# A change to a kernel

A Trainium2 kernel in raw Bass. Each change is traced through the code before it is run; then its result is given, and at the end why.

## The inputs

From the reference program:

~~~python
kernel_name = 'mk_decoder_preln_d1_seqx_r8_14fb7f'
~~~

The reference program's inputs, by name, type and shape:

~~~text
x: float32 [8, 128, 256]
ctx_2048: float32 [8, 128, 256]
mask_Bx1x2048_fk1: float32 [8, 1, 256]
L0_attn_w_qkv: float32 [768, 256]
L0_attn_w_out: float32 [256, 256]
L0_attn_w_c1: float32 [64, 256]
L0_attn_w_c2: float32 [1, 64]
L0_xattn_Wq: float32 [128, 128]
L0_xattn_bq: float32 [128]
L0_xattn_Wk: float32 [128, 128]
L0_xattn_bk: float32 [128]
L0_xattn_Wv: float32 [128, 128]
L0_xattn_bv: float32 [128]
L0_ffn_expert_bias: float32 [8]
L0_ffn_gate_w: float32 [8, 256]
L0_ffn_w1: float32 [8, 128, 256]
L0_ffn_w2: float32 [8, 256, 128]
L0_ffn_w3: float32 [8, 128, 256]
L0_ffn_sw1: float32 [128, 256]
L0_ffn_sw2: float32 [256, 128]
L0_ffn_sw3: float32 [128, 256]
~~~

## The kernel

This version passes the check below. Parts that the changes do not touch are left out, as marked.

~~~python
from contextlib import ExitStack
import concourse.bass as bass
from concourse import mybir
import numpy as np
F32 = mybir.dt.float32
BF16 = mybir.dt.bfloat16
ALU = mybir.AluOpType
ACT = mybir.ActivationFunctionType
AX = mybir.AxisListType
P = 128
B, D = 8, 256
PAIRS = B // 2
H = 16
HD1, HD2 = D // H, P // H
E = 8
# ... lines 16 to 18 left out
MASKED = -1.0e30
EPS = 1e-5
# ... lines 21 to 31 stand in the diff
def columns(batches):
    return slice(P * batches.start, P * batches.stop)
# ... lines 34 to 36 left out
def banks_of(batches):
    if batches == FIRST:
        return Banks((A0, A1), B0, F1)
    if batches == SECOND:
# ... lines 41 to 47 stand in the diff
def wait(engine, sem, count):
    if not (isinstance(count, int) and count == 0):
        engine.wait_ge(sem, count)
class Chain:
    def __init__(self, engine, sem, links):
        self.engine, self.sem, self.links = engine, sem, links
    def start(self, turn):
        self.base, self.n = turn * self.links, 0
    def link(self, instruction):
        instruction.then_inc(self.sem, 1)
        self.n += 1
        self.engine.wait_ge(self.sem, self.base + self.n)
    def end(self):
        assert self.n == self.links, self.n
def decoder(nc, x, ctx_in, mask, wqkv, wout, wq, wk, wv, bq, bk, bv, ebias, gate, w13, w2,
            cos, sin, keep_qk, keep_kq, ident, lower, out):
    with ExitStack() as stack:
        def sb(name, shape, dt=F32):
            return stack.enter_context(nc.sbuf_tensor(name, shape, dt))
        def sem(name):
            return stack.enter_context(nc.semaphore(name))
        ps = stack.enter_context(nc.psum_tensor("ps", [P, 8, 512], F32))
# ... lines 70 to 102 left out
        stack1 = [sb(f"stack1_{n}", [P, H, D], BF16) for n in "qk"]
        v1 = sb("v1", [P, 2, H, 32])
        max1 = sb("max1", [P, 2, H])
        mrest1 = sb("mrest1", [P, 2, H])
        mparts1 = sb("mparts1", [P, 2, P], BF16)
        mT1 = sb("mT1", [3 * H, D], BF16)
# ... lines 109 to 113 left out
        m_bc = sb("m_bc", [P, 2, D])
        m_bcs = sb("m_bcs", [P, 2, D])
# ... lines 116 to 128 stand in the diff
        o2s = sb("o2s", [P, 2, D])
        ez = sb("ez", [P, 2, E])
# ... lines 131 to 138 left out
        mrow_q = g_bc[0:B, 0:6, :].bitcast(BF16).rearrange("b e (u t) -> b (e u) t", u=2)
        mrow_k = prob[0:B, 4:7, :].bitcast(BF16).rearrange("b e (u t) -> b (e u) t", u=4)
        u13 = sb("u13", [P, 2, 2, D])
        m_all, m_pen, m_r = u13[0:B, 0, 0], u13[0:B, 0, 1], u13[0:B, 1]
        tanh_u = sb("tanh_u", [P, 2, D])
        u_times_u3 = sb("u_times_u3", [P, 2, D])
        hT = sb("hT", [P, 2, D])
        d_stack1 = nc.dram_tensor("d_stack1", [2, SLOTS, P, 2, D], BF16).ap()
# ... lines 147 to 153 stand in the diff
        ld_keep = sem("ld_keep")
        ld_rest = sem("ld_rest")
# ... lines 156 to 158 left out
        mall_ld = sem("mall_ld")
        small_fills = sem("small_fills")
        fills1 = sem("fills1")
        fills2 = sem("fills2")
        consts = sem("consts")
        mrow_chain = sem("mrow_chain")
        mrow_st = sem("mrow_st")
# ... lines 166 to 185 left out
        mparts1_ready = sem("mparts1_ready")
# ... lines 187 to 204 left out
        qk2_done = sem("qk2_done")
        v2t_ready = sem("v2t_ready")
        v2_ready = sem("v2_ready")
        high2 = sem("high2")
        rest2_ready = sem("rest2_ready")
# ... lines 210 to 216 stand in the diff
        mparts2_ready = sem("mparts2_ready")
        mT2_ps = sem("mT2_ps")
        mT2_sb = sem("mT2_sb")
        mrow2_ld = [sem(f"mrow2_ld{a}") for a in range(2)]
# ... lines 221 to 243 left out
        h_ready = sem("h_ready")
        down = sem("down")
# ... lines 246 to 252 stand in the diff
            engine.wait_ge(rope_done, 2 * j + 2)
            isa.tensor_tensor(qk1[:], qk1[:], parts1[:, 0], ALU.subtract).then_inc(rest1_ready, 1)
            engine.wait_ge(mid1, j + 1)
            engine.wait_ge(rest1_ready, j + 1)
            isa.tensor_tensor(parts1[:, 2], qk1[:], parts1[:, 1], ALU.subtract).then_inc(parts1_ready, 1)
        @block.sync
        def _(sp):
            def load_x(j):
                sp.dma_start(x_in[:], x[bass.ds(2 * j, 2)].rearrange("a s d -> s a d")).then_inc(x_ld, 16)
            def load_ctx(i):
                sp.dma_start(ctx_sb[:], ctx_in[bass.ds(2 * i, 2)].rearrange("a s d -> s a d")).then_inc(ctx_ld, 16)
# ... lines 264 to 269 left out
            def self_part(j, c):
                sp.wait_ge((high1, mid1)[c], j + 1)
                for n in range(2):
                    slots = HOLDS[n][c]
                    k = len(range(*slots.indices(SLOTS)))
                    sp.dma_start(d_stack1[n, slots].rearrange("c p t s -> p c (t s)"),
                                 parts1[:, c, n:n + 1, :].broadcast_to([P, k, 2 * D])).then_inc(parts1_st, 16)
# ... lines 277 to 290 left out
            def self_max(j):
                sp.wait_ge(mT1_sb, j + 1)
                sp.dma_start(stack1[0][MAX_ROW:B_ROWS], mT1[:]).then_inc(mrow1_ld, 16)
# ... lines 294 to 297 left out
            def self_out_load(j, a):
                cols = slice(P * a, P * (a + 1))
                sp.wait_ge(o1_st[a], 16 * (j + 1))
                for k in range(KT):
                    half = d_o1[8 * k:8 * k + 8, :, cols]
                    sp.dma_start(o1d[:, k, cols], half[:, 0:HD1, :]).then_inc(o1_ld[a], 16)
                    sp.dma_start(o1s[:, k, cols], half[:, HD1:2 * HD1, :]).then_inc(o1_ld[a], 16)
            def self_out(j):
                for a in range(2):
# ... lines 307 to 341 stand in the diff
                sp.wait_ge(o2_st, 16 * (2 * i + a + 1))
                sp.dma_start(o2d[:, a, :], d_o2[a, :, 0:HD2, :]).then_inc(o2_ld[a], 16)
                sp.dma_start(o2s[:, a, :], d_o2[a, :, HD2:2 * HD2, :]).then_inc(o2_ld[a], 16)
            def body(i, has_self, has_experts):
# ... lines 346 to 372 left out
            def store(i):
                sp.wait_ge(x3_ready, i + 1)
                sp.dma_start(out[bass.ds(2 * i, 2)].rearrange("a s d -> s a d"), x2[:]).then_inc(out_st, 16)
            def store_batch(turn, a):
                sp.wait_ge(x3_ready, turn + 1)
                sp.dma_start(out[2 * (PAIRS - 1) + a], x2[:, a, :]).then_inc(out_st, 16)
# ... lines 379 to 388 left out
            self_stacks(0)
            sp.dma_start(wout_sb[:], wout.rearrange("(k p) n -> p k n", p=P)).then_inc(ld_rest, 16)
# ... lines 391 to 402 stand in the diff
            body(PAIRS - 1, False, True)
            store_batch(TURN0, 0)
            store_batch(TURN1, 1)
            sp.wait_ge(out_st, 16 * (PAIRS + 1))
        @block.tensor
        def _(pe):
            def self_turn(j):
                pe.wait_ge(xn1_ready, j + 1)
                wait(pe, x1_ready, j)
                for k in range(KT):
                    for a in range(2):
                        mm = pe.transpose(ps[:, F0, D * k + P * a:D * k + P * (a + 1)],
                                          xn1[:, a, P * k:P * (k + 1)], id_f[:])
                mm.then_inc(xT1_ps, 1)
            def self_project(j, n):
# ... lines 418 to 420 left out
                for t in range(2):
                    for k in range(KT):
                        mm = pe.matmul(ps[:, (F1, F0)[n], D * t:D * (t + 1)],
                                       wqkv_sb[:, k, D * n + P * t:D * n + P * (t + 1)], xn1T[:, k, :],
                                       start=(k == 0), stop=(k == KT - 1))
                mm.then_inc(proj1, 1)
            def self_project_v(j):
# ... lines 428 to 430 left out
                for a in range(2):
                    for k in range(KT):
                        mm = pe.matmul(ps[:, F1, D * a:D * (a + 1)], xn1T[:, k, P * a:P * (a + 1)],
                                       wqkv_sb[:, k, 2 * D:3 * D], start=(k == 0), stop=(k == KT - 1))
                mm.then_inc(proj1, 1)
            def self_max_scores(j, chunks):
                for c in chunks:
                    a, h0 = c // 4, 4 * (c % 4)
                    if c == 0:
                        pe.wait_ge(stack1_ld, N_STACK1 * (j + 1))
# ... lines 441 to 445 left out
                    bank = ps[:, (F0, F1)[c % 2], :]
                    pe.matmul(bank, id_b[:], keep_sb[:, 0].rearrange("p g s -> p (g s)"), start=True, stop=False,
                              skip_group_check=True)
                    for n in range(4):
                        cols = slice(P * a, P * (a + 1))
                        mm = pe.matmul(bank[:, P * n:P * (n + 1)], stack1[0][0:A_ROWS, h0 + n, cols],
                                       stack1[1][0:A_ROWS, h0 + n, cols], start=False, stop=(n == 3),
                                       skip_group_check=True)
                    mm.then_inc(scores_a1, 1)
            def self_turn_max(j):
                pe.wait_ge(mparts1_ready, j + 1)
                mT = ps[:, F0, :].bitcast(BF16)
                for a in range(2):
                    mm = pe.transpose(mT[:, P * a:P * (a + 1)], mparts1[:, a], id_b[:])
                mm.then_inc(mT1_ps, 1)
            def self_exp_scores(j, c):
# ... lines 462 to 467 left out
                bank = ps[:, SELF_BANKS[c % 4], :]
                pe.matmul(bank, id_b[:], keep_sb[:, 1].rearrange("p g s -> p (g s)"), start=True, stop=False,
                          skip_group_check=True)
                for n in range(4):
                    cols = slice(P * a, P * (a + 1))
                    mm = pe.matmul(bank[:, P * n:P * (n + 1)], stack1[1][0:B_ROWS, h0 + n, cols],
                                   stack1[0][0:B_ROWS, h0 + n, cols], start=False, stop=(n == 3),
                                   skip_group_check=True)
                mm.then_inc(scores_b1, 1)
            def self_values(j, c):
# ... lines 478 to 481 left out
                for n in range(4):
                    mm = pe.matmul(ps[32 * n:32 * n + 32, F1, P * g:P * (g + 1)], v1[:, a, 4 * g + n, :],
                                   prob[:, c, P * n:P * (n + 1)], start=True, stop=True)
                mm.then_inc(values1, 1)
# ... lines 486 to 490 left out
            def self_project_out(j, a):
                pe.wait_ge(attn_ready, 2 * j + a + 1)
                for k in range(KT):
                    mm = pe.matmul(ps[:, F0, D * a:D * (a + 1)], attnT[:, k, P * a:P * (a + 1)],
                                   wout_sb[:, k, :], start=(k == 0), stop=(k == KT - 1))
                mm.then_inc(oproj, 1)
            def cross_project_context(i):
                pe.wait_ge(ctx_ld, 16 * (i + 1))
                wait(pe, mT2_sb, 2 * i)
                wait(pe, exp2, 32 * i)
                for a in range(2):
                    pe.matmul(ps[:, A0 + a, D:2 * D], wx_sb[:, 1, :], ctx_sb[:, a, :], start=True, stop=True)
                for n in range(4):
                    mm = pe.matmul(ps[:, B0, P * n:P * (n + 1)], ctx_sb[:, n // 2, P * (n % 2):P * (n % 2 + 1)],
                                   wx_sb[:, 2, :], start=True, stop=True)
                mm.then_inc(ctx_proj, 1)
            def cross_project(i):
                pe.wait_ge(xn2_ready, i + 1)
# ... lines 509 to 530 stand in the diff
                if a == 0:
                    wait(pe, o2_sb, 2 * i)
                mT = ps[:, (PV, A0)[a], :].bitcast(BF16)
                for t in range(2):
                    mm = pe.transpose(mT[:, P * t:P * (t + 1)], mparts2[:, a, t], id_b[:])
# ... lines 536 to 550 stand in the diff
                    pe.wait_ge(exp2, 32 * i + 16 * a + 4 * g + 4)
                    if g == 0:
                        pe.wait_ge(v2_ready, i + 1)
                        if a == 0:
                            pe.wait_ge(mT2_sb, 2 * i + 1)
                        else:
                            pe.wait_ge(o2_sb, 2 * i + 1)
                for n in range(4):
                    h = 4 * g + n
                    mm = pe.matmul(ps[32 * n:32 * n + 32, PV + g // 2, D * (g % 2):D * (g % 2 + 1)],
                                   v2[:, 2 * a + t, h, :], prob[:, h % 8, D * t:D * (t + 1)],
                                   start=(t == 0), stop=(t == 1))
                if t == 1:
                    mm.then_inc(values2, 1)
# ... lines 565 to 569 left out
            def experts_prepare(i, batches=BOTH, has_self=False):
                bank, rows = banks_of(batches), range(batches.start, batches.stop)
                pe.wait_ge(xn3_ready, i + 1)
                for k in range(KT):
                    for a in rows:
                        mm = pe.transpose(ps[:, bank.up[0], D * k + P * a:D * k + P * (a + 1)],
                                          xn3[:, a, P * k:P * (k + 1)], id_f[:])
                mm.then_inc(xT3_ps, 1)
# ... lines 578 to 580 left out
                for a in rows:
                    for k in range(KT):
                        mm = pe.matmul(ps[:, bank.down, E * a:E * (a + 1)], xn3T[:, k, P * a:P * (a + 1)],
                                       gate_sb[:, k, :], start=(k == 0), stop=(k == KT - 1))
                mm.then_inc(logits, 1)
            def expert_up(i, n, batches=BOTH):
# ... lines 587 to 589 left out
                for w in range(2):
                    for k in range(KT):
                        mm = pe.matmul(ps[:, banks_of(batches).up[n % 2], D * w + cols.start:D * w + cols.stop],
                                       w13_sb[:, e, k, w, :], xn3T[:, k, cols], start=(k == 0), stop=(k == KT - 1))
                mm.then_inc(up, 1)
            def experts_gates(i, q, batches=BOTH):
# ... lines 596 to 599 left out
                for n in range(2):
                    for a in range(batches.start, batches.stop):
                        e = 2 * q + n
                        mm = pe.matmul(ps[:, banks_of(batches).gates, D * n + P * a:D * n + P * (a + 1)],
                                       gates[:, a, e:e + 1].broadcast_to([P, P]), id_f[:], start=True, stop=True)
                mm.then_inc(g_ps, 1)
            def expert_down(i, n, batches=BOTH):
                e = ORDER[n]
                pe.wait_ge(h_ready, 9 * i + n + 1)
                for a in range(batches.start, batches.stop):
                    mm = pe.matmul(ps[:, banks_of(batches).down, D * a:D * (a + 1)], hT[:, n % 2, P * a:P * (a + 1)],
                                   w2_sb[:, e, :], start=(n == 0 and a == batches.start), stop=(n == E),
                                   skip_group_check=True)
                mm.then_inc(down, 1)
# ... lines 614 to 629 left out
            def body(i, has_self, has_experts):
                j = i + 1
                cross_project(i)
                if has_experts:
                    experts_rest(i - 1, has_self=has_self)
                elif has_self:
# ... lines 636 to 642 stand in the diff
                        if step < 2:
# ... lines 644 to 659 stand in the diff
                if has_self:
                    self_max_scores(j, range(1))
                for n, (scores, values) in enumerate((((0, 3), (0, 2)), ((1, 0), (0, 3)), ((1, 1), None))):
# ... lines 663 to 710 left out
        def _(act):
            def self_tokens(j):
                act.wait_ge(xT1_ps, j + 1)
                act.copy(xn1T[:].rearrange("p k s -> p (k s)"), ps[:, F0, :]).then_inc(xT1_sb, 1)
            def self_split(j):
                act.wait_ge(rope_done, 2 * j + 2)
                act.copy(parts1[:, 0], qk1[:]).then_inc(high1, 1)
# ... lines 718 to 720 left out
                act.copy(v1[:, :, :, 0:HD1], ps[:, F1, :].rearrange("p (a h d) -> p a h d", a=2, h=H)
                         ).then_inc(v1_ready, 1)
                act.wait_ge(rest1_ready, j + 1)
                act.copy(parts1[:, 1], qk1[:]).then_inc(mid1, 1)
            def self_turn_max(j):
                act.wait_ge(mT1_ps, j + 1)
                act.copy(mT1[:], ps[0:3 * H, F0, :].bitcast(BF16)[:, 0:D]).then_inc(mT1_sb, 1)
            def self_exponential(j, c):
# ... lines 729 to 735 stand in the diff
                               scale=float(HD1) ** -0.5).then_inc(exp1, 1)
            def self_out(j, a):
                act.wait_ge(values1, 8 * j + 4 * a + 4)
                wait(act, o1_st[a], 16 * j)
                act.copy(o1[:, :, P * a:P * (a + 1)], ps[:, F1, :].rearrange("p (g s) -> p g s", g=4)
# ... lines 741 to 747 stand in the diff
                    act.wait_ge(scores_b2, 32 * i + u + 1)
                    if u < 8:
                        wait(act, values2, 8 * i)
                    elif h % 4 == 0:
                        act.wait_ge(values2, 8 * i + u // 4 - 1)
                    act.activation(prob[:, h % 8, :], ps[:, B0 + h % 2, :], ACT.Exp).then_inc(exp2, 1)
# ... lines 754 to 758 left out
            def cross_high(i):
                act.wait_ge(qk2_done, 2 * i + 2)
                for a in range(2):
                    ins = act.copy(parts2[:, 0, :, a], qk2[:, a])
                ins.then_inc(high2, 1)
            def cross_mid(i):
# ... lines 765 to 767 left out
                ins.then_inc(mid2, 1)
# ... lines 769 to 798 left out
            def residual_base(i):
                act.wait_ge(x1_ready, i + 1)
                wait(act, out_st, 16 * i)
                act.copy(x2[:], x1[:]).then_inc(x2_based, 1)
# ... lines 803 to 837 left out
                    tanh_up(i, 0)
            act.dma_start(cos_sb[:], cos).then_inc(ld_tables, 16)
# ... lines 840 to 846 stand in the diff
            act.dma_start(bqk_sb[:, 0:1], bq).then_inc(ld_rest, 16)
            act.dma_start(bqk_sb[:, 1:2], bk).then_inc(ld_rest, 16)
            act.dma_start(bv_sb[:], bv.broadcast_to([P, P])).then_inc(ld_rest, 16)
            act.dma_start(ebias_sb[:], ebias.broadcast_to([P, E])).then_inc(ld_rest, 16)
            act.dma_start(gate_sb[:], gate.rearrange("(k p) n -> p k n", p=P)).then_inc(ld_rest, 16)
            act.dma_start(lower_sb[:].rearrange("p e f -> p (e f)"), lower.broadcast_to([P, E * E])).then_inc(ld_rest, 16)
# ... lines 853 to 871 left out
        def _(pool):
            nc.gpsimd.memset(minus_half[:], -0.5).then_inc(small_fills, 1)
            def inverse_deviation(which, turn):
                pool.wait_ge(var_ready[which], turn + 1)
                nc.gpsimd.tensor_tensor(rstd[:], var_eps[:], minus_half[:], ALU.pow).then_inc(rstd_ready[which], 1)
            def self_sine(j):
                for n in range(2):
                    pool.wait_ge(rope_read, 2 * j + n + 1)
                    part = swapped[:, n, :].rearrange("p (g s) -> p g s", g=4)
                    nc.gpsimd.tensor_tensor(part, part, sin_sb[:].rearrange("p (o s) -> p o s", o=1)
                                            .broadcast_to([P, 4, P]), ALU.mult).then_inc(sin_done, 1)
            def cross_mask_values(i):
                pool.wait_ge(v2t_ready, i + 1)
# ... lines 885 to 920 left out
            nc.gpsimd.memset(mparts1[:], 0.0).then_inc(fills1, 1)
            pool.wait_ge(fills1, 2)
            nc.gpsimd.memset(stack1[1][MAX_ROW:P], 1.0).then_inc(fills1, 1)
            pool.wait_ge(fills1, 3)
            pool.wait_ge(ld_tables, 32)
# ... lines 926 to 938 stand in the diff
            body(PAIRS - 1, False, True)
# ... lines 940 to 946 left out
        def _(dve):
            v = nc.vector
            ln = [Chain(dve, s, 2) for s in (ln1_chain, ln2_chain, ln3_chain)]
            def layer_norm(which, turn, src, xn, ready, batches=BOTH):
                chain = ln[which]
# ... lines 952 to 958 left out
                chain.link(ins)
                v.tensor_scalar(var_eps[:, batches], moments[:, batches, 1:2], EPS, None, ALU.add).then_inc(var_ready[which], 1)
                dve.wait_ge(rstd_ready[which], turn + 1)
                for a in range(batches.start, batches.stop):
                    ins = v.tensor_scalar(xn[:, a, :], src[:, a, :], moments[:, a, 0:1], rstd[:, a, :],
                                          ALU.subtract, ALU.mult)
                ins.then_inc(ready, 1)
                chain.end()
# ... lines 967 to 973 stand in the diff
                for n, src in enumerate((m_pen, m_all)):
                    part = [mrow_q[:, 3 * n + c, :] for c in range(3)]
                    mrow.link(v.tensor_copy(part[0], src[:]))
                    mrow.link(v.tensor_tensor(m_r[:, n, :], src[:], part[0], ALU.subtract))
                    mrow.link(v.tensor_copy(part[1], m_r[:, n, :]))
                    if n == 0:
                        mrow.link(v.tensor_tensor(part[2], m_r[:, n, :], part[1], ALU.subtract))
                v.tensor_tensor(mrow_q[:, 5, :], m_r[:, 1, :], mrow_q[:, 4, :], ALU.subtract).then_inc(mrow_chain, 1)
                mrow.n += 1
                dve.wait_ge(mrow_chain, mrow.n)
                for r in (2, 3):
                    v.tensor_copy(mrow_q[:, 3 * r:3 * r + 3, :], mrow_q[:, 3:6, :])
                for c in range(3):
                    src = mrow_q[:, c:c + 1, :]
                    ins = v.tensor_copy(mrow_k[:, 3 + 3 * c:6 + 3 * c, :], src.broadcast_to([B, 3, D]))
                assert mrow.n == 10
# ... lines 990 to 1002 stand in the diff
                wait(dve, xT1_ps, j)
                layer_norm(0, j, x_in, xn1, xn1_ready)
            def self_rope(j, n):
                dve.wait_ge(proj1, 3 * j + n + 1)
                v.tensor_tensor(qk1[:, n, :].rearrange("p (g s) -> p g s", g=4),
                                ps[:, (F1, F0)[n], :].rearrange("p (g s) -> p g s", g=4),
                                cos_sb[:].rearrange("p (o s) -> p o s", o=1).broadcast_to([P, 4, P]), ALU.mult)
                v.stream_shuffle(swapped[:, n, :], ps[:, (F1, F0)[n], :], [lane ^ H for lane in range(32)]
# ... lines 1011 to 1015 left out
            def self_max(j):
                for c in range(8):
                    a, h0 = c // 4, 4 * (c % 4)
                    dve.wait_ge(scores_a1, 8 * j + c + 1)
# ... lines 1020 to 1026 stand in the diff
                v.reciprocal(o1s[:, :, cols], o1s[:, :, cols]).then_inc(o1_inverse, 1)
                dve.wait_ge(o1_inverse, 2 * j + a + 1)
                v.tensor_tensor(attnT[:, :, cols], o1d[:, :, cols], o1s[:, :, cols], ALU.mult).then_inc(attn_ready, 1)
# ... lines 1030 to 1039 left out
            def cross_bias(i):
                dve.wait_ge(mbc_ld, 48 * (i + 1))
                v.tensor_scalar(m_bcs[:], m_bc[:], float(HD2) ** -0.5, None, ALU.mult).then_inc(mbcs_ready, 1)
# ... lines 1043 to 1045 left out
                for a in range(2):
                    v.scalar_tensor_tensor(qk2[:, a, 0, :], ps[:, A0 + a, 0:D], bqk_sb[:, 0:1], m_bcs[:, a, :],
                                           ALU.add, ALU.mult)
                    v.scalar_tensor_tensor(qk2[:, a, 1, :], ps[:, A0 + a, D:2 * D], bqk_sb[:, 1:2], m_bc[:, a, :],
                                           ALU.add, ALU.mult).then_inc(qk2_done, 1)
            def cross_value_bias(i):
                dve.wait_ge(ctx_proj, i + 1)
                wait(dve, v2_ready, i)
                v.tensor_tensor(v2t[:], ps[:, B0, :].rearrange("p (n c) -> p n c", n=4),
                                bv_sb[:].rearrange("p (o c) -> p o c", o=1).broadcast_to([P, 4, P]), ALU.add
                                ).then_inc(v2t_ready, 1)
            def cross_rest(i):
                dve.wait_ge(high2, i + 1)
                for a in range(2):
                    ins = v.tensor_tensor(qk2[:, a], qk2[:, a], parts2[:, 0, :, a], ALU.subtract)
                ins.then_inc(rest2_ready, 1)
            def cross_low(i):
                dve.wait_ge(mid2, i + 1)
                dve.wait_ge(rest2_ready, i + 1)
                for a in range(2):
# ... lines 1066 to 1078 stand in the diff
                dve.wait_ge(o2_ld[a], 32 * (i + 1))
                x2c.link(v.reciprocal(o2s[:, a, :], o2s[:, a, :]))
                x2c.link(v.tensor_tensor(o2d[:, a, :], o2d[:, a, :], o2s[:, a, :], ALU.mult))
                x2c.link(v.tensor_tensor(o2d[:, a, :], o2d[:, a, :], m_bc[:, a, :], ALU.mult))
# ... lines 1083 to 1086 left out
            def experts_norm(i, batches=BOTH):
                dve.wait_ge(x2_ready, 2 * PAIRS if batches == SECOND else 2 * i + batches.stop)
# ... lines 1089 to 1104 left out
            def hidden(i, n, batches=BOTH):
# ... lines 1106 to 1110 left out
                v.scalar_tensor_tensor(hT[:, n % 2, cols], tanh_u[:, n % 2, cols], 1.0, u_times_u3[:, n % 2, cols],
                                       ALU.add, ALU.mult).then_inc(h_ready, 1)
# ... lines 1113 to 1133 left out
            def experts_rest(i, first, batches=BOTH, meanwhile=None):
# ... lines 1135 to 1146 left out
                v.scalar_tensor_tensor(x2[:, batches], ps[:, banks_of(batches).down, :]
                                       .rearrange("p (a d) -> p a d", a=2)[:, batches], 0.5,
                                       x2[:, batches], ALU.mult, ALU.add).then_inc(x3_ready, 1)
            def body(i, has_self, has_experts):
# ... lines 1151 to 1156 left out
                if has_experts:
                    hidden(f, 0)
                cross_rest(i)
                if has_experts:
                    read_up(f, 2)
                    hidden(f, 1)
                cross_low(i)
# ... lines 1164 to 1170 stand in the diff
                            self_rope_sum(j, step - 1)
                else:
                    self_norm(j)
                    for n in range(2):
# ... lines 1175 to 1183 stand in the diff
                cross_out(i, 0)
                if has_self:
# ... lines 1186 to 1208 left out
            for a in range(2):
                self_normalise(0, a)
# ... lines 1211 to 1217 stand in the diff
            body(PAIRS - 1, False, True)
            experts_norm(TURN0, FIRST)
            experts_route(TURN0, FIRST)
            for turn, batches in ((TURN0, FIRST), (TURN1, SECOND)):
                read_up(turn, 0, batches)
                experts_rest(turn, 1, batches)
def _tables():
    inv = 1.0 / 10000.0 ** (np.arange(0, HD1, 2, dtype=np.float32) / HD1)
# ... lines 1226 to 1231 left out
    lower = (np.arange(E)[None, :] < np.arange(E)[:, None]).astype(np.float32).reshape(1, E * E)
    return cos, sin, keep, np.ascontiguousarray(keep.T), np.eye(P, dtype=np.float32), lower
def kernel(**inputs):
    import concourse.bacc as _bacc
    from concourse.bass_utils import run_bass_kernel_spmd as _run
    get = {k: np.asarray(v) for k, v in inputs.items()}
    depth, head = np.arange(HD1)[:, None], np.arange(H)[None, :]
# ... lines 1239 to 1245 stand in the diff
    w13 = np.stack([w1, w3]).reshape(2, E + 1, P, KT, P).transpose(4, 1, 3, 0, 2)
    arrays = {
        "x": get["x"], "ctx": get["ctx_2048"], "mask": get["mask_Bx1x2048_fk1"],
        "wqkv": wqkv[rows].T, "wout": get["L0_attn_w_out"].T,
        "wq": get["L0_xattn_Wq"][cross].T, "wk": get["L0_xattn_Wk"][cross].T, "wv": get["L0_xattn_Wv"].T,
        "bq": get["L0_xattn_bq"][cross][:, None], "bk": get["L0_xattn_bk"][cross][:, None],
# ... lines 1252 to 1265 left out
~~~

## The check

Each version is built for the chip and then run in the instruction-level simulator with its race detector on. The run must end, and the outputs must be finite and agree with the reference within bounds. A version can fail by a data race, a semaphore race, a deadlock, NaN or inf, wrong values, a read of memory that it has not written, or a refusal by the build. The simulator fills memory that was never written with NaN and refuses most reads of bytes that still belong to an earlier tile. The race detector takes semaphore waits and drains, with what follows from them, as order. Queue order serves between TensorE's matmuls and transposes, except in the row-tile case below; on another engine it does not order a compute instruction's write after an earlier compute instruction's read, whatever the distance. It also counts as data races, when nothing orders them, two engines on one PSUM bank and 32-partition quadrant, reads included; two matmuls from different row tiles of one tiling mode into one bank and quadrant; and two Pool instructions in which different Q7 cores both read or both write the same 16 partitions, the cores being counted from each operand's start partition. A wait on an engine's compute instruction covers its earlier compute instructions. Most reads of SBUF or PSUM bytes last written under another tensor's name are refused, padding included.

## Change 1, to the kernel above

~~~diff
--- before.py
+++ after.py
@@ -21,11 +21,19 @@
 SLOTS = 6
 HOLDS = ((slice(0, 3), slice(3, 5)),
          (slice(1, 6, 2), slice(2, 5, 2)))
+HOLDS2 = ((slice(0, 3), slice(3, 5), slice(5, 6)),
+          (slice(1, 6, 2), slice(2, 5, 2), slice(0, 1)))
 LOW = (5, 0)
 UPPER = (slice(0, 5), slice(1, 6))
 MASK_ROW, MASK_ROWS = SLOTS * HD2, 12
 MAX_ROW = 96
 A_ROWS, B_ROWS = MAX_ROW, MAX_ROW + 3
+HALF = P // 2
+U = H // 2
+MAX_ROW2 = MASK_ROW + MASK_ROWS
+A_ROWS2, B_ROWS2 = MAX_ROW2, MAX_ROW2 + 3
+A_TURNS = U + H
+ONES_BF16 = float(np.full(2, 0x3F80, np.uint16).view(np.float32)[0])
 A0, A1, B0, B1, PV, F0, F1 = 0, 1, 2, 3, 4, 6, 7
 BOTH, FIRST, SECOND = slice(0, 2), slice(0, 1), slice(1, 2)
 TURN0, TURN1 = PAIRS - 1, PAIRS
@@ -41,7 +49,7 @@
         return Banks((B1, PV), PV + 1, F0)
     return Banks((PV, B1), PV + 1, F1)
 SELF_BANKS = (F0, A1, B0, B1)
-A_BANKS = ((A0, A1, B0, B1), (A0, A1))
+WIDE_BANKS, NARROW_BANKS = (A0, B0), (A0, A1)
 NORM_AT = 5
 SECOND_AT = 2
 ORDER = (E,) + tuple(range(E))
@@ -116,13 +124,13 @@
         m_col = sb("m_col", [P, 2, 2])
         qk2 = sb("qk2", [P, 2, 2, D])
         parts2 = sb("parts2", [P, 3, 2, 2, D], BF16)
-        stack2 = [[sb(f"stack2_{a}{n}", [P, H, D], BF16) for n in "qk"] for a in range(2)]
+        stack2 = [sb(f"stack2_{n}", [P, U, 2, D], BF16) for n in "qk"]
         v2t = sb("v2t", [P, 4, P])
         v2 = sb("v2", [P, 4, H, 32])
         max2 = sb("max2", [P, 2, 2, H])
         mrest2 = sb("mrest2", [P, 2, 2, H])
         mparts2 = sb("mparts2", [P, 2, 2, P], BF16)
-        mT2 = sb("mT2", [3 * H, 2, D], BF16)
+        mT2 = sb("mT2", [P, 2, D], BF16)
         prob = sb("prob", [P, 8, 512])
         o2 = sb("o2", [P, 4, D])
         o2d = sb("o2d", [P, 2, D])
@@ -147,7 +155,7 @@
         d_stack2 = nc.dram_tensor("d_stack2", [2, SLOTS, P, 2, D], BF16).ap()
         d_o1 = nc.dram_tensor("d_o1", [H, 32, D], F32).ap()
         d_o2 = nc.dram_tensor("d_o2", [2, H, 32, D], F32).ap()
-        d_mrow = nc.dram_tensor("d_mrow", [2, B, MASK_ROWS, D], BF16).ap()
+        d_mrow = nc.dram_tensor("d_mrow", [2, PAIRS, MASK_ROWS, 2, D], BF16).ap()
         ld_ident = sem("ld_ident")
         ld_qkv = [sem(f"ld_qkv{n}") for n in range(3)]
         ld_tables = sem("ld_tables")
@@ -210,7 +218,7 @@
         mid2 = sem("mid2")
         parts2_ready = sem("parts2_ready")
         parts2_st = sem("parts2_st")
-        stack2_ld = [sem(f"stack2_ld{a}") for a in range(2)]
+        stack2_ld = sem("stack2_ld")
         scores_a2 = sem("scores_a2")
         max2_done = sem("max2_done")
         mp2_chain = sem("mp2_chain")
@@ -246,7 +254,7 @@
         x3_ready = sem("x3_ready")
         out_st = sem("out_st")
         block = stack.enter_context(nc.Block())
-        N_STACK1, N_STACK2 = 16 * 8, 16 * 6
+        N_STACK1, N_STACK2 = 16 * 8, 16 * 8
         REST = 12
         def self_parts(engine, isa, j):
             engine.wait_ge(high1, j + 1)
@@ -307,35 +315,38 @@
                     self_out_store(j, a)
                 for a in range(2):
                     self_out_load(j, a)
+            def cross_part(i, c):
+                for n in range(2):
+                    slots = HOLDS2[n][c]
+                    k = len(range(*slots.indices(SLOTS)))
+                    sp.dma_start(d_stack2[n, slots].rearrange("c p a t -> p c (a t)"),
+                                 parts2[:, c, n:n + 1].rearrange("p n a t -> p n (a t)")
+                                 .broadcast_to([P, k, 2 * D])).then_inc(parts2_st, 16)
             def cross_stacks(i):
-                for c, done in enumerate((high2, mid2)):
-                    sp.wait_ge(done, i + 1)
+                sp.wait_ge(high2, i + 1)
+                cross_part(i, 0)
+                sp.wait_ge(mid2, i + 1)
+                cross_part(i, 1)
+                sp.wait_ge(parts2_ready, i + 1)
+                cross_part(i, 2)
+                sp.wait_ge(parts2_st, 96 * (i + 1))
+                for half in range(2):
                     for n in range(2):
-                        slots = HOLDS[n][c]
-                        k = len(range(*slots.indices(SLOTS)))
-                        sp.dma_start(d_stack2[n, slots].rearrange("c p a t -> p c (a t)"),
-                                     parts2[:, c, n:n + 1].rearrange("p n a t -> p n (a t)")
-                                     .broadcast_to([P, k, 2 * D])).then_inc(parts2_st, 16)
-                sp.wait_ge(parts2_ready, i + 1)
-                for a in range(2):
+                        sp.dma_start(stack2[n][HALF * half:HALF * half + MASK_ROW].rearrange("r u a t -> r (u a t)"),
+                                     d_stack2[n].rearrange("c (d j u) a t -> (c d) j (u a t)", j=2, u=U)[:, half, :]
+                                     ).then_inc(stack2_ld, 16)
+            def cross_mask_rows(i):
+                for half in range(2):
                     for n in range(2):
-                        sp.dma_start(stack2[a][n][HD2 * LOW[n]:HD2 * (LOW[n] + 1)], parts2[:, 2, n, a, :]
-                                     ).then_inc(stack2_ld[a], 16)
-                sp.wait_ge(parts2_st, 64 * (i + 1))
-                for a in range(2):
-                    for n in range(2):
-                        sp.dma_start(stack2[a][n][HD2 * UPPER[n].start:HD2 * UPPER[n].stop],
-                                     d_stack2[n, UPPER[n], :, a].rearrange("c (d h) t -> (c d) h t", h=H)
-                                     ).then_inc(stack2_ld[a], 16)
-            def cross_mask_rows(i):
-                for a in range(2):
-                    for n in range(2):
-                        rows = d_mrow[n, bass.ds(2 * i + a, 1)].rearrange("a r (o t) -> (a r) o t", o=1)
-                        sp.dma_start(stack2[a][n][MASK_ROW:MASK_ROW + MASK_ROWS],
-                                     rows.broadcast_to([MASK_ROWS, H, D])).then_inc(stack2_ld[a], 16)
+                        rows = d_mrow[n, bass.ds(i, 1)].rearrange("o r a t -> r o (a t)")
+                        sp.dma_start(stack2[n][HALF * half + MASK_ROW:HALF * half + MAX_ROW2]
+                                     .rearrange("r u a t -> r u (a t)"),
+                                     rows.broadcast_to([MASK_ROWS, U, 2 * D])).then_inc(stack2_ld, 16)
             def cross_max(i, a):
                 sp.wait_ge(mT2_sb, 2 * i + a + 1)
-                sp.dma_start(stack2[a][0][MAX_ROW:B_ROWS], mT2[:, a, :]).then_inc(mrow2_ld[a], 16)
+                for half in range(2):
+                    sp.dma_start(stack2[0][HALF * half + MAX_ROW2:HALF * half + B_ROWS2, :, a, :],
+                                 mT2[HALF * half:HALF * half + 3 * U, a, :]).then_inc(mrow2_ld[a], 16)
             def cross_out(i, a):
                 sp.wait_ge(o2_sb, 2 * i + a + 1)
                 sp.dma_start(d_o2[a].rearrange("(g q) r t -> (q r) g t", q=4), o2[:]).then_inc(o2_st, 16)
@@ -391,12 +402,13 @@
             load_ctx(0)
             load_masks(0)
             sp.wait_ge(mrow_chain, 11)
-            sp.dma_start(d_mrow[0], mrow_q).then_inc(mrow_st, 16)
-            sp.dma_start(d_mrow[1], mrow_k).then_inc(mrow_st, 16)
+            for a in range(2):
+                for n, rows in enumerate((mrow_q, mrow_k)):
+                    sp.dma_start(d_mrow[n, :, :, a, :], rows[PAIRS * a:PAIRS * (a + 1)]).then_inc(mrow_st, 16)
             self_max(0)
             self_out(0)
-            sp.wait_ge(mrow_st, 32)
-            sp.wait_ge(fills2, 8)
+            sp.wait_ge(mrow_st, 64)
+            sp.wait_ge(fills2, 4)
             body(0, True, False)
             with sp.Fori(1, PAIRS - 1) as i:
                 body(i, True, True)
@@ -509,22 +521,29 @@
                 for a in range(2):
                     mm = pe.matmul(ps[:, A0 + a, 0:D], wx_sb[:, 0, :], xn2[:, a, :], start=True, stop=True)
                 mm.then_inc(q2_proj, 1)
-            def cross_max_scores(i, a, chunks):
-                for c in chunks:
-                    if c == 0:
-                        pe.wait_ge(stack2_ld[a], N_STACK2 * (i + 1))
-                        if a == 0:
-                            pe.wait_ge(qk2_done, 2 * i + 2)
-                            pe.wait_ge(v2t_ready, i + 1)
-                    if a == 0 and c >= 4:
-                        pe.wait_ge(max2_done, 32 * i + c - 3)
-                    elif a == 1:
-                        pe.wait_ge(max2_done, 32 * i + 16 + c - 1 if c >= 2 else 32 * i + 13 + c)
-                    for n in range(2):
-                        h = 2 * (c % 8) + n
-                        mm = pe.matmul(ps[:, A_BANKS[a][c % len(A_BANKS[a])], D * n:D * (n + 1)],
-                                       stack2[a][0][0:A_ROWS, h, P * (c // 8):P * (c // 8 + 1)],
-                                       stack2[a][1][0:A_ROWS, h, :], start=True, stop=True)
+            def cross_max_scores_wide(i, pairs):
+                for u in pairs:
+                    if u == 0:
+                        pe.wait_ge(stack2_ld, N_STACK2 * (i + 1))
+                        pe.wait_ge(qk2_done, 2 * i + 2)
+                        pe.wait_ge(v2t_ready, i + 1)
+                    if u >= 2:
+                        pe.wait_ge(max2_done, A_TURNS * i + u - 1)
+                    for t in range(2):
+                        for half in range(2):
+                            rows = slice(HALF * half, HALF * half + A_ROWS2)
+                            mm = pe.matmul(ps[:, WIDE_BANKS[u % 2] + half, D * t:D * (t + 1)],
+                                           stack2[0][rows, u, 0, P * t:P * (t + 1)],
+                                           stack2[1][rows, u, 0, :], start=True, stop=True)
+                    mm.then_inc(scores_a2, 1)
+            def cross_max_scores(i, chunks):
+                for h in chunks:
+                    pe.wait_ge(max2_done, A_TURNS * i + (U + h - 1 if h >= 2 else U - 1))
+                    rows = slice(HALF * (h % 2), HALF * (h % 2) + A_ROWS2)
+                    for t in range(2):
+                        mm = pe.matmul(ps[:, NARROW_BANKS[h % 2], D * t:D * (t + 1)],
+                                       stack2[0][rows, h // 2, 1, P * t:P * (t + 1)],
+                                       stack2[1][rows, h // 2, 1, :], start=True, stop=True)
                     mm.then_inc(scores_a2, 1)
             def cross_turn_max(i, a):
                 pe.wait_ge(mparts2_ready, 2 * i + a + 1)
@@ -536,15 +555,16 @@
                 mm.then_inc(mT2_ps, 1)
             def cross_exp_scores(i, a, h0):
                 if h0 == 0:
-                    pe.wait_ge(mrow2_ld[a], 16 * (i + 1))
+                    pe.wait_ge(mrow2_ld[a], 32 * (i + 1))
                 for h in (h0, h0 + 1):
                     u = 16 * a + h
                     if u >= 2:
                         pe.wait_ge(exp2, 32 * i + u - 1)
+                    rows = slice(HALF * (h % 2), HALF * (h % 2) + B_ROWS2)
                     for t in range(2):
                         mm = pe.matmul(ps[:, B0 + h % 2, D * t:D * (t + 1)],
-                                       stack2[a][1][0:B_ROWS, h, P * t:P * (t + 1)],
-                                       stack2[a][0][0:B_ROWS, h, :], start=True, stop=True)
+                                       stack2[1][rows, h // 2, a, P * t:P * (t + 1)],
+                                       stack2[0][rows, h // 2, a, :], start=True, stop=True)
                     mm.then_inc(scores_b2, 1)
             def cross_values(i, a, g, t):
                 if t == 0:
@@ -636,7 +656,7 @@
                     self_turn(j)
                 for step in range(3):
                     if has_experts:
-                        cross_max_scores(i, 0, range(4 * step, 4 * step + 4))
+                        cross_max_scores_wide(i, range(2 * step, 2 * step + 2))
                     if step == 0 and has_experts:
                         pe.wait_ge(x3_ready, i)
                     if has_self:
@@ -644,16 +664,16 @@
                             self_project(j, step)
                         else:
                             self_project_v(j)
-                cross_max_scores(i, 0, range(12 if has_experts else 0, 16))
-                cross_max_scores(i, 1, range(2))
+                cross_max_scores_wide(i, range(6 if has_experts else 0, U))
+                cross_max_scores(i, range(2))
                 cross_turn_max(i, 0)
-                cross_max_scores(i, 1, range(2, 8))
+                cross_max_scores(i, range(2, 8))
                 for t in range(2):
                     cross_half(i, (0, 0), None, t)
-                    cross_max_scores(i, 1, range(8 + 2 * t, 10 + 2 * t))
+                    cross_max_scores(i, range(8 + 2 * t, 10 + 2 * t))
                 for t in range(2):
                     cross_half(i, (0, 1), (0, 0), t)
-                    cross_max_scores(i, 1, range(12 + 2 * t, 14 + 2 * t))
+                    cross_max_scores(i, range(12 + 2 * t, 14 + 2 * t))
                 cross_half(i, (0, 2), (0, 1), 0)
                 cross_turn_max(i, 1)
                 cross_half(i, (0, 2), (0, 1), 1)
@@ -729,7 +749,7 @@
                 act.wait_ge(scores_b1, 8 * j + c + 1)
                 if c == 0:
                     if isinstance(j, int) and j == 0:
-                        act.wait_ge(mrow_st, 32)
+                        act.wait_ge(mrow_st, 64)
                     else:
                         act.wait_ge(values2, 8 * j)
                 act.activation(prob[:, c, :], ps[:, SELF_BANKS[c % 4], :], ACT.Exp,
@@ -741,7 +761,7 @@
                          ).then_inc(o1_sb, 1)
             def turn_max(i, a):
                 act.wait_ge(mT2_ps, 2 * i + a + 1)
-                act.copy(mT2[:, a, :], ps[0:3 * H, (PV, A0)[a], :].bitcast(BF16)[:, 0:D]).then_inc(mT2_sb, 1)
+                act.copy(mT2[:, a, :], ps[:, (PV, A0)[a], :].bitcast(BF16)[:, 0:D]).then_inc(mT2_sb, 1)
             def exponentials(i, a, heads):
                 for h in heads:
                     u = 16 * a + h
@@ -840,7 +860,9 @@
             act.dma_start(sin_sb[:], sin).then_inc(ld_tables, 16)
             act.dma_start(keep_f[:, 0, :], keep_qk).then_inc(ld_keep, 16)
             act.dma_start(keep_f[:, 1, :], keep_kq).then_inc(ld_keep, 16)
-            act.dma_start(m_all[:], mask.rearrange("b o t -> b (o t)")).then_inc(mall_ld, 16)
+            for a in range(2):
+                act.dma_start(m_all[PAIRS * a:PAIRS * (a + 1)],
+                              mask.rearrange("(i a) o t -> a i (o t)", a=2)[a]).then_inc(mall_ld, 16)
             self_tokens(0)
             for n, w in enumerate((wq, wk, wv)):
                 act.dma_start(wx_sb[:, n, :], w).then_inc(ld_rest, 16)
@@ -926,13 +948,11 @@
             self_sine(0)
             nc.gpsimd.memset(v2[:], 1.0).then_inc(fills2, 1)
             nc.gpsimd.memset(mparts2[:], 0.0).then_inc(fills2, 1)
-            for a in range(2):
-                for n in range(2):
-                    nc.gpsimd.memset(stack2[a][n][:].bitcast(F32), 0.0).then_inc(fills2, 1)
-            pool.wait_ge(fills2, 6)
-            for a in range(2):
-                nc.gpsimd.memset(stack2[a][1][MAX_ROW:P], 1.0).then_inc(fills2, 1)
-            pool.wait_ge(fills2, 8)
+            for half in range(2):
+                rows = slice(HALF * half + 32, HALF * (half + 1))
+                nc.gpsimd.memset(stack2[1][rows].rearrange("r u a t -> r (u a t)").bitcast(F32), ONES_BF16
+                                 ).then_inc(fills2, 1)
+            pool.wait_ge(fills2, 4)
             body(0, True, False)
             with pool.Fori(1, PAIRS - 1) as i:
                 body(i, True, True)
@@ -967,7 +987,7 @@
             mrow = Chain(dve, mrow_chain, 11)
             def mask_rows():
                 mrow.start(0)
-                dve.wait_ge(mall_ld, 16)
+                dve.wait_ge(mall_ld, 32)
                 v.memset(mrow_k[:, 0:3, :], 1.0)
                 mrow.link(v.tensor_scalar(m_pen[:], m_all[:], -1.0, 1.0, ALU.mult, ALU.add))
                 mrow.link(v.tensor_scalar(m_pen[:], m_pen[:], -NEG, None, ALU.mult))
@@ -990,13 +1010,12 @@
                 ins.then_inc(mrow_chain, 1)
             mp1 = Chain(dve, mp1_chain, 3)
             mp2 = Chain(dve, mp2_chain, 3)
-            def max_parts(chain, turn, top, rest, parts, ready):
-                parts = parts[:, :, 0:3 * H].rearrange("p t (c h) -> p t c h", c=3)
+            def max_parts(chain, turn, top, rest, part, ready):
                 chain.start(turn)
-                chain.link(v.tensor_scalar(parts[:, :, 0, :], top, -1.0, None, ALU.mult))
-                chain.link(v.scalar_tensor_tensor(rest, top, -1.0, parts[:, :, 0, :], ALU.mult, ALU.subtract))
-                chain.link(v.tensor_copy(parts[:, :, 1, :], rest))
-                v.tensor_tensor(parts[:, :, 2, :], rest, parts[:, :, 1, :], ALU.subtract).then_inc(ready, 1)
+                chain.link(v.tensor_scalar(part[0], top, -1.0, None, ALU.mult))
+                chain.link(v.scalar_tensor_tensor(rest, top, -1.0, part[0], ALU.mult, ALU.subtract))
+                chain.link(v.tensor_copy(part[1], rest))
+                v.tensor_tensor(part[2], rest, part[1], ALU.subtract).then_inc(ready, 1)
                 chain.end()
             def self_norm(j):
                 dve.wait_ge(x_ld, 16 * (j + 1))
@@ -1020,7 +1039,8 @@
                     v.tensor_reduce(max1[:, a, h0:h0 + 4], ps[:, (F0, F1)[c % 2], :].rearrange("p (g s) -> p g s", g=4),
                                     AX.X, ALU.max).then_inc(max1_done, 1)
                 dve.wait_ge(max1_done, 8 * (j + 1))
-                max_parts(mp1, j, max1[:], mrest1[:], mparts1, mparts1_ready)
+                parts = mparts1[:, :, 0:3 * H].rearrange("p t (c h) -> p t c h", c=3)
+                max_parts(mp1, j, max1[:], mrest1[:], [parts[:, :, c] for c in range(3)], mparts1_ready)
             def self_normalise(j, a):
                 cols = slice(P * a, P * (a + 1))
                 dve.wait_ge(o1_ld[a], 64 * (j + 1))
@@ -1066,13 +1086,23 @@
                     ins = v.tensor_tensor(parts2[:, 2, :, a], qk2[:, a], parts2[:, 1, :, a], ALU.subtract)
                 ins.then_inc(parts2_ready, 1)
             def cross_max_parts(i, a):
-                dve.wait_ge(max2_done, 32 * i + 16 * a + 16)
-                max_parts(mp2, 2 * i + a, max2[:, a], mrest2[:, a], mparts2[:, a], mparts2_ready)
-            def cross_max(i, a, chunks):
-                for c in chunks:
-                    dve.wait_ge(scores_a2, 32 * i + 16 * a + c + 1)
-                    v.tensor_reduce(max2[:, a, c // 8, 2 * (c % 8):2 * (c % 8) + 2],
-                                    ps[:, A_BANKS[a][c % len(A_BANKS[a])], :].rearrange("p (g s) -> p g s", g=2), AX.X, ALU.max
+                dve.wait_ge(max2_done, A_TURNS * i + (A_TURNS if a else U))
+                parts = mparts2[:, a].rearrange("p t (j r) -> p (t j) r", j=2)
+                max_parts(mp2, 2 * i + a, max2[:, a].rearrange("p t (j u) -> p (t j) u", j=2),
+                          mrest2[:, a].rearrange("p t (j u) -> p (t j) u", j=2),
+                          [parts[:, :, U * c:U * (c + 1)] for c in range(3)], mparts2_ready)
+            def cross_max_wide(i, pairs):
+                for u in pairs:
+                    dve.wait_ge(scores_a2, A_TURNS * i + u + 1)
+                    bank = WIDE_BANKS[u % 2]
+                    v.tensor_reduce(max2[:, 0].rearrange("p t (j u) -> p j t u", j=2)[:, :, :, u],
+                                    ps[:, bank:bank + 2, :].rearrange("p j (t s) -> p j t s", t=2), AX.X, ALU.max
+                                    ).then_inc(max2_done, 1)
+            def cross_max(i, chunks):
+                for h in chunks:
+                    dve.wait_ge(scores_a2, A_TURNS * i + U + h + 1)
+                    v.tensor_reduce(max2[:, 1, :, U * (h % 2) + h // 2],
+                                    ps[:, NARROW_BANKS[h % 2], :].rearrange("p (t s) -> p t s", t=2), AX.X, ALU.max
                                     ).then_inc(max2_done, 1)
             def cross_out(i, a):
                 x2c.start(2 * i + a)
@@ -1164,7 +1194,7 @@
                 if has_experts:
                     experts_rest(f, 3, meanwhile=j if has_self else None)
                     for step in range(4):
-                        cross_max(i, 0, range(4 * step, 4 * step + 4))
+                        cross_max_wide(i, range(2 * step, 2 * step + 2))
                         if has_self and step < 2:
                             self_rope(j, step)
                         if has_self and 0 < step < 3:
@@ -1175,9 +1205,9 @@
                         self_rope(j, n)
                     for n in range(2):
                         self_rope_sum(j, n)
-                    cross_max(i, 0, range(16))
+                    cross_max_wide(i, range(U))
                 cross_max_parts(i, 0)
-                cross_max(i, 1, range(16))
+                cross_max(i, range(H))
                 cross_max_parts(i, 1)
                 if has_self:
                     self_max(j)
@@ -1211,7 +1241,7 @@
             dve.wait_ge(ld_rest, 16 * REST)
             cross_value_bias(0)
             self_residual(0)
-            dve.wait_ge(fills2, 6)
+            dve.wait_ge(fills2, 2)
             body(0, True, False)
             with dve.Fori(1, PAIRS - 1) as i:
                 body(i, True, True)
@@ -1239,7 +1269,8 @@
     own = (head * HD1 + depth).reshape(-1)
     wqkv = get["L0_attn_w_qkv"]
     rows = np.concatenate([own, D + own, 2 * D + np.arange(D)])
-    cross = (np.arange(H)[None, :] * HD2 + np.arange(HD2)[:, None]).reshape(-1)
+    pair, half = np.arange(U)[None, None, :], np.arange(2)[None, :, None]
+    cross = ((2 * pair + half) * HD2 + np.arange(HD2)[:, None, None]).reshape(-1)
     w1 = np.concatenate([get["L0_ffn_w1"], get["L0_ffn_sw1"][None]])
     w3 = np.concatenate([get["L0_ffn_w3"], get["L0_ffn_sw3"][None]])
     w2 = np.concatenate([get["L0_ffn_w2"], get["L0_ffn_sw2"][None]])
~~~

### Trace

1. Hunks in order.
- Constants: `HOLDS2`, `HALF`=64, `U`=8, `MAX_ROW2`, `A_ROWS2`, `B_ROWS2`, `A_TURNS`=24, `ONES_BF16`.
- `WIDE_BANKS`=(0,2), `NARROW_BANKS`=(0,1).
- `stack2` becomes two tensors [128,8,2,256]; `mT2` gets 128 partitions.
- `d_mrow` reshaped; one `stack2_ld`; `N_STACK2`=128.
- SP: `cross_part`, `cross_stacks`, `cross_mask_rows`, `cross_max` rewritten; four `mrow_st` stores; `fills2` wait 4.
- PE: wide and narrow max scores; exp scores use rows from 0 or 64; body calls.
- ACT: `mrow_st` 64; full-partition `mT2` copy; two mask loads.
- Pool: zero fills removed, ones fill.
- DVE: `mall_ld` 32, `max_parts`, the reduces, `fills2` 2.
- Host: `cross` permutation.

2. Rows. HD2=8, `MASK_ROW`=48, `MAX_ROW2`=60, `B_ROWS2`=63. Per half, stack DMAs write rows 0-47, mask DMAs rows 48-59, `cross_max` rows 60-62 of `stack2[0]` for batch a. `stack2[1]` rows 60-62 come from the ones fill of rows 32-63 and 96-127. A-matmuls read rows 0-59, B-matmuls 0-62: all are written, so the removed zero fills are not missed. SP's `wait_ge(fills2, 4)` puts the fill before the DMAs into rows 32-59, and PE inherits that through `stack2_ld`.

3. Counts. `parts2_st`: 3 parts × 2 = 6 DMAs = 96, as waited. `stack2_ld`: 4 stack + 4 mask DMAs = 128. `mrow2_ld[a]`: 2 DMAs = 32. `mrow_st` 64, `mall_ld` 32. `fills2`: two memsets plus two = 4; DVE needs only `mparts2`, the second, so 2. `scores_a2` and `max2_done`: 8+16 = 24 per trip. All agree.

4. Slots. q: slots 0-2 high, 3-4 mid, 5 low. k: 1,3,5 high, 2,4 mid, 0 low. This equals the old `LOW=(5,0)`, and all six slots of `d_stack2` are written. Layout `(d j u)` matches `cross`, head = 2u+j; `h % 2` selects the half and `h // 2` the pair. `max2` index `U*(h%2)+h//2` matches `(j u)`; `mparts2` columns 64j+8c+u transpose to partitions 64j+8c+u, which `mT2[HALF*half:+24]` reads in (c,u) order. Mask row i of half a is batch 2i+a, matching `rows[PAIRS*a:...]` into `d_mrow[n,:,:,a,:]`. Values are consistent.

5. Wide pass against DVE. u=0 writes banks 0,1; u=1 banks 2,3; u=2 writes 0,1 after `max2_done >= 24i+1` (reduce 0); u=7 writes 2,3 after 24i+6 (reduce 5). Narrow h=0,1 wait 24i+7, reduce u=6, the last reader of banks 0,1. h=2 waits 24i+9 (narrow reduce 0); h=15 waits 24i+22 (narrow reduce 13). These close.

6. Row tiles. The Trainium skill, "PSUM — Partial Sum Buffer", states that different row tiles cannot access one bank at once and that software must synchronise them. All A and B matmuls have K=60 or 63 starting at partition 0 or 64, two row tiles. Which tile writes which bank? Wide: `WIDE_BANKS[u%2]+half`: tile 0 writes banks 0,2, tile 64 banks 1,3. Narrow: h even, tile 0, bank 0; h odd, tile 64, bank 1. Exp: `B0+h%2`: tile 0 bank 2, tile 64 bank 3. Among these no bank sees two tiles.

7. Other small-K matmuls into banks 0-3? `cross_project`, `cross_project_context`, expert matmuls and transposes have K=128. Self scores use rows 0:96 or 0:99 from partition 0, more than 64 rows, so the full-height mode; `self_exp_scores` writes `SELF_BANKS` = (6,1,2,3). The rule covers tiles of one tiling mode only. Additionally, wide u=0 waits `qk2_done`, which follows the projections into 0,1, and `v2t_ready` for bank 2. No conflict is shown.

8. Does the merged `stack2` create a write-after-read? `cross_stacks(i+1)` now overwrites both batches at once. It waits `high2 >= i+2`, which follows `qk2_done`, which follows `q2_proj` of trip i+1; that matmul comes after all trip-i score matmuls on PE, and a wait covers the earlier ones. Closed. `cross_mask_rows(i)` has no wait of its own; its place in the SP `body` is in the left-out lines. Before the change it wrote both batches in one call too, so whatever guarded it had to cover batch 1's last readers, the same exp matmuls; the set of readers is not extended.

9. `cross_max(i,0)` writes rows 60-62, a=0, while narrow matmuls read rows 0-59, a=1: disjoint partitions. `cross_max(i,1)` writes a=1 columns while exp matmuls read a=0 columns: interleaved but disjoint 512-byte runs. Against trip i-1 readers, `mT2_sb` follows `mT2_ps` on PE. Closed.

10. Bank A0 at `cross_turn_max(i,1)`: `mparts2_ready` follows `max2_done >= 24i+24`, so all narrow reduces are done. First exp scores into banks 2,3 (u=0,1, no `exp2` wait): `mrow2_ld[0]` follows `mparts2_ready`, hence `max2_done >= 24i+8`, covering reduce u=7. The full-partition ACT copy reads what the [128,128] transposes wrote on all 128 partitions; `mparts2` is zero-filled elsewhere.

11. Bank B1=3 and experts. Experts use `up`=(PV,B1). Previously bank 3 was first written at c=3 in step 0; now at u=1 in step 0, both before `pe.wait_ge(x3_ready, i)`. The old c=3 had no extra wait (c<4) beyond those at c=0, which are `stack2_ld`, `qk2_done`, `v2t_ready`; u=0 keeps the three. `stack2_ld` follows `parts2_ready` from `cross_low`, the same dependency as before. The readers of bank 3 in `experts_rest` are left out; the ordering into step 0 is not weakened by any printed line.

12. Deadlock? PE step s issues u=2s,2s+1 needing reduces up to 2s-1; DVE does reduces 2s,2s+1 then `self_rope`. PE step 1 needs reduces 0,1, done before `self_rope(j,0)`, whose projection PE issued in step 0. No cycle. Without experts, DVE ropes first, PE projects first. `cross_max_scores(i, range(2))` precedes `cross_turn_max(i,0)`, needing only reduce 6.

13. Pool fills. The rule counts cores from each operand's start partition and flags two Pool instructions in which different cores write the same 16 partitions. The memsets have no waits between them: `v2[:]` from partition 0 writes partitions 32-47 with core 2; the ones fill of rows 32-63 writes partitions 32-47 with core 0 counted from start 32. Are these ordered? In the old code `pool.wait_ge(fills2, 6)` stood between the full-partition memsets and the one starting at `MAX_ROW`=96; the `fills1` code does the same with `pool.wait_ge(fills1, 2)`. That wait also ordered overlapping bytes there, but it is removed now. The offset memsets directly follow `mparts2[:]` with nothing between. By the rule as stated, which speaks of partitions and not bytes, core 2 (`v2`, `mparts2`) and core 0 (rows 32-47 of `stack2[1]`) both write partitions 32-47 unordered; likewise core 6 and core 0 on 96-111. The Trainium skill, "GPSIMD Engine Reference", states that consecutive Pool instructions are no barrier between cores. This is a data race under the check. The two ones fills touch disjoint partitions between themselves.

14. Legality. Start partitions 32 and 96 with 32 rows, matmul bases 0 and 64, and a two-bank PSUM read on DVE are ordinary. DMA from `mrow_q[4:8]` is a partition slice on dim 0. SBUF use falls by about 16 KiB.

15. Weighing. Counts, layout and PSUM banks close. The fault of step 13 stands in the prologue, on every schedule, since no wait separates the memsets. The doubt is whether the detector demands common bytes or a common tensor; the stated rule names partitions only. Forecast: a data race among the Pool fills.

Verdict before the run: it fails with a data race (chance of passing: 35 in 100).

### Result

The version failed with a data race.

~~~text
RaceCondition: Serialization hazard (Pool instruction with Q7 core 2 writing SBUF partitions 32-47 then Pool instruction with Q7 core 0 writing SBUF partitions 32-47): the earlier instruction is Pool instruction #14 and engine Pool is only synchronized with Pool instructions through #10 when the current instruction issues; two Q7 cores both reading, or both writing, the same 16 SBUF partitions at the same time can corrupt data and hang the Pool engine (seen on trn2 hardware). Make the Pool engine wait for the earlier instruction's completion before it issues the current one.
Earlier instruction:
I-2987 :  PL Memset out=[dt.bfloat16@mparts2_set:[[512, 128], [1, 512]]] mode=Const constant=0  update:S[fills2]++1
Current instruction:
I-2988 :  PL Memset out=[dt.float32@stack2_k_set+65536:[[2048, 32], [1, 2048]]] mode=Const constant=1065369472  update:S[fills2]++1
~~~

## Trying a fix

Step 13 found it: `mparts2` (I-2987, core 2, partitions 32-47) and the `stack2_k` fill from partition 32 (I-2988, core 0) lack a wait. Only #10 is covered, not #14. One `fills2` wait at 2 before the loop also covers the `v2` fill and partitions 96-127.

~~~diff
--- before.py
+++ after.py
@@ -949,4 +949,5 @@
             nc.gpsimd.memset(v2[:], 1.0).then_inc(fills2, 1)
             nc.gpsimd.memset(mparts2[:], 0.0).then_inc(fills2, 1)
+            pool.wait_ge(fills2, 2)
             for half in range(2):
                 rows = slice(HALF * half + 32, HALF * (half + 1))
~~~

The wait counts both full-partition fills, so every earlier Pool instruction is finished before the offset ones fills start; those two share no partitions, and the existing wait at 4 follows them. The total stays 4, and the increments after the wait of DVE at 2 are ordered after those it counts. No cycle arises, since the increments come before the wait on Pool. The remaining risk is a second fault in the rewritten loop, which the prologue failure hid. Chance of passing: 86 in 100.

The patched version passed the check.

The run confirms that the wait at 2 clears the reported race and that the simulator finds no other; the patched version was not run on a chip. The patch cures the fault: both full-partition fills complete before the first offset fill starts. It gives up the overlap of those fills at that point of the prologue, and nothing of the change. The two ones fills share no partitions, so the printed code shows no further place to mend.

## Why change 1 failed

The deciding rule comes from the check: two Pool instructions in which different Q7 cores write the same 16 partitions need a wait or an explicit drain between them, the cores being counted from each operand's start partition, whatever tensor each writes. Before the change, `pool.wait_ge(fills2, 6)` stood ahead of the memsets that start at `MAX_ROW`, so every full-partition fill had finished. On trn2 the hazard can corrupt data and hang the Pool engine.

The trace in hindsight. Step 13 decided it, and the result settles the doubt of step 15: common partitions suffice, and a common tensor or common bytes are not required.

Steps 8 and 11 rested in part on left-out lines (the place of `cross_mask_rows`, the readers of bank 3). The patched version leaves both unchanged and passes the simulator check.

To carry over. When a change removes a Pool wait, or adds a Pool compute instruction or changes the start partition of one of its operands, compare each pair of Pool instructions that no wait or drain orders: number the cores from each operand's start partition and see whether two different cores both write, or both read, the same 16 partitions, even in different tensors.
